# A change to a kernel

A Trainium2 kernel in raw Bass. Each change is traced through the code before it is run; then its result is given, and at the end why.

## The inputs

From the reference program:

~~~python
kernel_name = 'mk_gnn_ffn_d2_gnn_r8_6fffb8'
~~~

The reference program's inputs, by name, type and shape:

~~~text
x: float32 [6250, 256]
src: int32 [106250]
dst: int32 [106250]
edge_weight1: float32 [106250, 1]
L0_gnn_Wq: float32 [256, 256]
L0_gnn_Wk: float32 [256, 256]
L0_gnn_Wv: float32 [256, 256]
L0_gnn_Wp: float32 [256, 256]
L0_gnn_bp: float32 [256]
L0_gnn_ln1_g: float32 [256]
L0_gnn_ln1_b: float32 [256]
L0_gnn_ln2_g: float32 [256]
L0_gnn_ln2_b: float32 [256]
L0_gnn_W1: float32 [256, 1024]
L0_gnn_b1: float32 [1024]
L0_gnn_W2: float32 [1024, 256]
L0_gnn_b2: float32 [256]
L0_ffn_attention_mask: float32 [8, 1, 1, 512]
L0_ffn_wr: float32 [256, 1]
L0_ffn_br: float32 [1]
L0_ffn_w1: float32 [256, 1024]
L0_ffn_b1: float32 [1024]
L0_ffn_w2: float32 [1024, 256]
L0_ffn_b2: float32 [256]
L1_gnn_W: float32 [256, 256]
L1_gnn_a_src: float32 [8, 32]
L1_gnn_a_dst: float32 [8, 32]
L1_gnn_gamma: float32 [256]
L1_gnn_beta: float32 [256]
L1_ffn_router_w: float32 [8, 256]
L1_ffn_w1: float32 [8, 682, 256]
L1_ffn_w2: float32 [8, 256, 682]
L1_ffn_w3: float32 [8, 682, 256]
~~~

## The kernel

This version passes the check below. Parts that the changes do not touch are left out, as marked.

~~~python
from contextlib import ExitStack
import concourse.bass as bass
from concourse import mybir
F32 = mybir.dt.float32
I32 = mybir.dt.int32
BF16 = mybir.dt.bfloat16
ALU = mybir.AluOpType
ACT = mybir.ActivationFunctionType
AX = mybir.AxisListType
P = 128
N = 6250
D = 256
H = 8
# ... lines 14 to 16 left out
KC = D // P
BLOCKS = 50
NPAD = BLOCKS * P
LAST_BLOCK = (N - 1) // P
PAIRS = BLOCKS // 2
# ... lines 22 to 33 left out
AGG = D + H
HC = HD + 1
CH = 16
QU = 4
# ... lines 38 to 40 left out
QBANKS, SUM_BANKS = 3, 2
# ... lines 42 to 51 left out
EHALF = EH // 2
assert HALVES * U == CHUNKS_OF * CH
assert NPAD - N >= P and STEPS >= HALVES * U >= EDGE_TILES + LAST_BLOCK and HALVES % 2 == 0 and KEEP == int(0.5 * N) - 1
class Phase:
# ... lines 56 to 65 left out
    def sb(self, name, shape, dt=F32):
        return self.ctx.enter_context(self.nc.sbuf_tensor(f"{self.name}_{name}", shape, dt))
    def ps(self, name, shape, dt=F32):
        return self.ctx.enter_context(self.nc.psum_tensor(f"{self.name}_{name}", shape, dt))
    def sem(self, name):
        sem = self.ctx.enter_context(self.nc.semaphore(f"{self.name}_{name}"))
        self.sems.append(sem.num)
        return sem
    def sems_of_pool(self, name, count):
        return [self.nc.alloc_semaphore(f"{self.name}_{name}{i}") for i in range(count)]
# ... lines 76 to 79 left out
        self.eng, self.sem, self.n = eng, sem, 0
# ... lines 81 to 120 left out
        ps_t = [m.ps(f"ps_t{i}", [P, 512]) for i in range(3)]
        s_in, s_iota, s_set, s_cmp, s_pe, s_idx = (m.sem(x) for x in ("in", "iota", "set", "cmp", "pe", "idx"))
# ... lines 123 to 125 left out
        s_dst, s_src, s_bias = m.sems_of_pool("gathered", 3)
# ... lines 127 to 267 left out
def late(n, by):
    return not isinstance(n, int) or n >= by
# ... lines 270 to 298 left out
        tails, heads, tails_last = ps_tp[0:1, P:2 * P], ps_tp[0:1, 2 * P:3 * P], ps_tp[0:1, 3 * P:3 * P + H]
# ... lines 300 to 755 left out
        tails, heads, tails_last = ps_tp[0:1, P:2 * P], ps_tp[0:1, 2 * P:3 * P], ps_tp[0:1, 3 * P:3 * P + H]
        carries, shrinks = ps_c[:, 0:16], ps_c[:, 16:16 + H]
        s_set, s_made, s_gt, s_rt, s_sd, s_off, s_rs = (m.sem(k) for k in ("set", "made", "gt", "rt", "sd", "off", "rs"))
        s_sum, s_score, s_turned, s_runs, s_row, s_v, s_carry, s_less = (
            m.sem(k) for k in ("sum", "score", "turned", "runs", "row", "v", "carry", "less"))
# ... lines 761 to 1168 left out
class Count:
    def __init__(self, eng, sem, n, per):
        self.eng, self.sem, self.n, self.per, self.i = eng, sem, n, per, 0
    def step(self, ins):
        self.i += 1
        return ins.then_inc(self.sem, 1)
    def here(self):
        self.eng.wait_ge(self.sem, self.n * self.per + self.i)
    def then(self, ins):
        self.step(ins)
        self.here()
    def done(self):
        assert self.i == self.per, self.i
def rounds(eng, body, count=PAIRS, first=2):
    assert count % 2 == 1 and first % 2 == 0
    for n in range(first):
        body(n, n % 2, 2)
    with eng.Fori(first // 2, count // 2 - 1) as it:
        body(it * 2, 0, 2)
        body(it * 2 + 1, 1, 2)
    for left in (2, 1, 0):
        body(count - 1 - left, left % 2, left)
def pair_rows(dram, n):
    return dram.rearrange("(b p) d -> p b d", p=P)[:, bass.ds(n * 2, 2), :]
LN_STEPS = 5
def norm_begin(nc, c, stat, x, s_var):
    for b in range(2):
        c.step(nc.vector.bn_stats(stat[:, 6 * b:6 * b + 6], x[:, b, :]))
    c.here()
    c.eng.nop(nofuse=True)
    for b in range(2):
        c.step(nc.vector.bn_aggr(stat[:, 12 + 2 * b:14 + 2 * b], stat[:, 6 * b:6 * b + 6]))
    c.here()
    nc.vector.tensor_scalar(stat[:, 16:18], stat[:, 12:16].rearrange("p (b s) -> p b s", b=2)[:, :, 1],
                            LN_EPS, None, ALU.add).then_inc(s_var, 1)
def norm_end(nc, c, stat, out, x, s_rstd, k, per):
    c.eng.wait_ge(s_rstd, c.n * per + k + 1)
    for b in range(2):
        ins = nc.vector.tensor_scalar(out[:, b, :], x[:, b, :], stat[:, 12 + 2 * b:13 + 2 * b], stat[:, 18 + b:19 + b],
                                      ALU.subtract, ALU.mult)
    c.then(ins)
# ... lines 1210 to 1214 left out
def project_qkv(nc, g, qa):
    with Phase(nc, "qkv") as m:
        w = m.sb("w", [P, KC, 3 * D])
        x = m.sb("x", [P, 2, 2, D])
        xn = m.sb("xn", [P, 2, 2, D])
        xt = m.sb("xt", [P, 2, KC, 2, P])
        kv = m.sb("kv", [P, 2, 2, 2 * D])
        stat = m.sb("stat", [P, 2, 20])
        ps_t = [m.ps(f"ps_t{i}", [P, 2, KC, P]) for i in range(2)]
        ps_kv = [[m.ps(f"ps_kv{i}{b}", [P, 2 * D]) for b in range(2)] for i in range(2)]
        ps_q = [m.ps(f"ps_q{i}", [P, 2, D]) for i in range(2)]
        s_w, s_ln, s_var, s_rstd, s_t, s_xt, s_mm, s_out = (
            m.sem(k) for k in ("w", "ln", "var", "rstd", "t", "xt", "mm", "out"))
        s_x, s_xnst, s_kvst = ([m.sem(f"{k}{i}") for i in range(2)] for k in ("x", "xnst", "kvst"))
        s_blank = m.sem("blank")
        block = m.block()
        LN = LN_STEPS
        @block.sync
        def _(sp):
            def load(n, slot):
                sp.dma_start(x[:, slot], pair_rows(g.x, n)).then_inc(s_x[slot], 16)
# ... lines 1236 to 1239 left out
            def turn(n, slot, more):
                sp.wait_ge(s_ln, n * LN + LN)
                if more == 2:
                    load(n + 2, slot)
                sp.dma_start(pair_rows(g.norm, n), xn[:, slot]).then_inc(s_xnst[slot], 16)
                sp.wait_ge(s_out, n * 3 + 2)
                sp.dma_start(pair_rows(g.kv_rows, n), kv[:, slot]).then_inc(s_kvst[slot], 16)
# ... lines 1247 to 1252 left out
            def turn(n, slot, more):
                pool.wait_ge(s_var, n + 1)
                nc.gpsimd.tensor_tensor(stat[:, slot, 18:20], stat[:, slot, 16:18], g.minus_half[:], ALU.pow).then_inc(s_rstd, 1)
# ... lines 1256 to 1261 left out
            def turn(n, slot, more):
                c = Count(v, s_ln, n, LN)
                v.wait_ge(s_x[slot], (n + (2 - slot)) * 8)
                if late(n, 2):
                    v.wait_ge(s_xnst[slot], (n - slot) * 8)
                    v.wait_ge(s_t, n - 1)
                norm_pair(nc, c, stat[:, slot], xn[:, slot], x[:, slot], s_var, s_rstd, 0, 1)
                c.done()
            rounds(v, turn)
        @block.tensor
        def _(pe):
            def transposes(n, slot):
                pe.wait_ge(s_ln, n * LN + LN)
                if late(n, 2):
                    pe.wait_ge(s_xt, n - 1)
                for b in range(2):
                    for k in range(KC):
                        last = nc.tensor.transpose(ps_t[slot][:, b, k, :], xn[:, slot, b, k * P:(k + 1) * P], g.ident[:])
                last.then_inc(s_t, 1)
            transposes(0, 0)
            pe.wait_ge(s_w, 48)
            def turn(n, slot, more):
# ... lines 1284 to 1286 left out
                for b in range(2):
                    for k in range(KC):
                        last = nc.tensor.matmul(ps_kv[slot][b][:], xt[:, slot, k, b, :], w[:, k, 0:2 * D],
# ... lines 1290 to 1293 left out
                for b in range(2):
                    for k in range(KC):
                        last = nc.tensor.matmul(ps_q[slot][:, b, :], xt[:, slot, k, b, :], w[:, k, 2 * D:3 * D],
# ... lines 1297 to 1300 left out
        def _(act):
            def evac_xt(n, slot):
                act.wait_ge(s_t, n + 1)
                if late(n, 2):
                    act.wait_ge(s_mm, n * 3 - 3)
                nc.scalar.activation(xt[:, slot].rearrange("p k b n -> p b k n"), ps_t[slot][:], ACT.Copy).then_inc(s_xt, 1)
            evac_xt(0, 0)
            def turn(n, slot, more):
                if late(n, 2):
                    act.wait_ge(s_kvst[slot], (n - slot) * 8)
                for b in range(2):
                    act.wait_ge(s_mm, n * 3 + b + 1)
                    nc.scalar.activation(kv[:, slot, b, :], ps_kv[slot][b][:], ACT.Copy).then_inc(s_out, 1)
                if more:
                    evac_xt(n + 1, 1 - slot)
                act.wait_ge(s_mm, n * 3 + 3)
                nc.scalar.activation(qa[:, 1:BLOCKS + 1, 0:D][:, bass.ds(n * 2, 2), :], ps_q[slot][:], ACT.Copy).then_inc(s_out, 1)
# ... lines 1318 to 1324 left out
def attention_out(nc, g, acc):
    with Phase(nc, "att") as m:
# ... lines 1327 to 1335 left out
        stat = m.sb("stat", [P, 20])
        ps_t = [m.ps(f"ps_t{i}", [P, 2, KC, P]) for i in range(2)]
        ps_o = [m.ps(f"ps_o{i}", [P, 2, D]) for i in range(2)]
        s_rec = m.sem("rec")
        s_w, s_o, s_c, s_var, s_rstd, s_t, s_ot, s_mm = (
            m.sem(k) for k in ("w", "o", "c", "var", "rstd", "t", "ot", "mm"))
        s_x, s_st = ([m.sem(f"{k}{i}") for i in range(2)] for k in ("x", "st"))
# ... lines 1343 to 1349 left out
            def turn(n, slot, more):
                if late(n, 2):
                    sp.wait_ge(s_c, n * OUT - OUT)
                sp.dma_start(h0[:, slot], pair_rows(g.norm, n)).then_inc(s_x[slot], 16)
                if late(n, 1):
                    sp.wait_ge(s_c, n * OUT)
                    sp.dma_start(pair_rows(g.hidden, n - 1), h1[:, 1 - slot]).then_inc(s_st[1 - slot], 16)
# ... lines 1357 to 1363 left out
            def turn(n, slot, more):
                pool.wait_ge(s_var, n + 1)
                nc.gpsimd.tensor_tensor(stat[:, 18:20], stat[:, 16:18], g.minus_half[:], ALU.pow).then_inc(s_rstd, 1)
            rounds(pool, turn)
        @block.tensor
        def _(pe):
            pe.wait_ge(s_w, 64)
            def transposes(n, slot):
                pe.wait_ge(s_o, n * OPS + OPS)
                if late(n, 2):
                    pe.wait_ge(s_ot, n - 1)
                for b in range(2):
                    for k in range(KC):
                        last = nc.tensor.transpose(ps_t[slot][:, b, k, :], o[:, slot, b, k * P:(k + 1) * P], g.ident[:])
                last.then_inc(s_t, 1)
            transposes(0, 0)
            def turn(n, slot, more):
                pe.wait_ge(s_ot, n + 1)
                if late(n, 2):
                    pe.wait_ge(s_c, n * OUT - OUT)
                for b in range(2):
                    for k in range(KC):
                        last = nc.tensor.matmul(ps_o[slot][:, b, :], ot[:, slot, k, b, :], w[:, k, :],
                                                start=(k == 0), stop=(k == KC - 1))
                last.then_inc(s_mm, 1)
                if more:
                    transposes(n + 1, 1 - slot)
            rounds(pe, turn)
        @block.scalar
        def _(act):
            def turn(n, slot, more):
                act.wait_ge(s_t, n + 1)
                if late(n, 2):
                    act.wait_ge(s_mm, n - 1)
                nc.scalar.activation(ot[:, slot].rearrange("p k b n -> p b k n"), ps_t[slot][:], ACT.Copy).then_inc(s_ot, 1)
            rounds(act, turn)
        @block.vector
        def _(v):
            v.wait_ge(s_w, 64)
            by_head = acc.rearrange("p b (h c) -> p b h c", c=HC)
            inverse(nc, v, rec, by_head[:, :, :, HD], s_rec)
            def normalise(n, slot):
                c = Count(v, s_o, n, OPS)
                if late(n, 2):
                    v.wait_ge(s_t, n - 1)
# ... lines 1409 to 1414 left out
            def turn(n, slot, more):
                c = Count(v, s_c, n, OUT)
                wide = lambda i: vec[:, i, :].unsqueeze(1).to_broadcast([P, 2, D])
                v.wait_ge(s_mm, n + 1)
                v.wait_ge(s_x[slot], (n + (2 - slot)) * 8)
# ... lines 1420 to 1426 left out
                if late(n, 2):
                    v.wait_ge(s_st[slot], (n - slot) * 8)
# ... lines 1429 to 1431 left out
def ffn(nc, g, name, rows, w1, b1, w2, func, loads, vectors, outs, epilogue, per, norms=0, tokens=None):
    chunks = FF // P
    count = PAIRS if tokens is None else tokens.shape[1] // 2
    x_step = 8 if tokens is None else 16
    with Phase(nc, name) as m:
# ... lines 1437 to 1441 left out
        idx = m.sb("idx", [P, 2, 2], I32)
        xt = m.sb("xt", [P, 2, KC, 2 * P])
# ... lines 1444 to 1447 left out
        stat = m.sb("stat", [P, max(1, norms), 20])
        ps_t = m.ps("ps_t", [P, KC, 2, P])
        ps_h = [m.ps(f"ps_h{i}", [P, 2 * P]) for i in range(4)]
        ps_y = [m.ps(f"ps_y{i}", [P, 2, D]) for i in range(2)]
        s_w, s_c, s_var, s_rstd, s_t, s_xt, s_up, s_act, s_y = (
            m.sem(k) for k in ("w", "c", "var", "rstd", "t", "xt", "up", "act", "y"))
        s_l, s_st = ([m.sem(f"{k}{i}") for i in range(2)] for k in ("l", "st"))
        s_x = [m.sem(f"x{i}") for i in range(2)] if tokens is None else m.sems_of_pool("x", 2)
        s_idx = m.sem("idx")
# ... lines 1457 to 1459 left out
        def _(sp):
            def load(n, slot):
                if late(n, 2):
                    sp.wait_ge(s_t, n - 1)
                sp.dma_start(hx[:, slot], pair_rows(rows, n)).then_inc(s_x[slot], 16)
            if tokens is None:
                load(0, 0)
            sp.dma_start(wa[:], w1.rearrange("(k p) n -> p k n", p=P)).then_inc(s_w, 16)
            sp.dma_start(wb[:], w2.rearrange("(c p) n -> p c n", p=P)).then_inc(s_w, 16)
            with nc.allow_non_contiguous_dma(reason="a bias by partition"):
                sp.dma_start(ba[:], b1.rearrange("(c p) -> p c", p=P)).then_inc(s_w, 16)
            for i, r in enumerate(vectors):
                sp.dma_start(vec[:, i, :], spread(r, D)).then_inc(s_w, 16)
            def store(n, slot):
                sp.wait_ge(s_c, n * per + per)
                for i, r in enumerate(outs):
                    sp.dma_start(pair_rows(r, n), lout[:, slot, i]).then_inc(s_st[slot], 16)
            def turn(n, slot, more):
                if more and tokens is None:
                    load(n + 1, 1 - slot)
                if loads and late(n, 2):
                    sp.wait_ge(s_c, n * per - per)
                for i, r in enumerate(loads):
                    sp.dma_start(lin[:, slot, i], pair_rows(r, n)).then_inc(s_l[slot], 16)
                if late(n, 1):
                    store(n - 1, 1 - slot)
            rounds(sp, turn, count)
            store(count - 1, 0)
            sp.wait_ge(s_st[0], 16 * len(outs) * (count // 2 + 1))
            sp.wait_ge(s_st[1], 16 * len(outs) * (count // 2))
        @block.gpsimd
        def _(pool):
            def turn(n, slot, more):
                for k in range(norms):
                    pool.wait_ge(s_var, n * norms + k + 1)
                    nc.gpsimd.tensor_tensor(stat[:, k, 18:20], stat[:, k, 16:18], g.minus_half[:], ALU.pow).then_inc(s_rstd, 1)
            def gather(n, slot, more):
                if late(n, 2):
                    pool.wait_ge(s_t, n - 1)
                pool.wait_ge(s_idx, n + 1)
                pool.nop(nofuse=True)
                for b in range(2):
                    nc.gpsimd.indirect_dma_start(hx[:, slot, b, :], None, rows,
                                                 bass.IndirectOffsetOnAxis(idx[:, slot, b:b + 1], 0)).then_inc(s_x[slot], 16)
            if norms:
                rounds(pool, turn, count)
            if tokens is not None:
                rounds(pool, gather, count)
        @block.tensor
        def _(pe):
            def transposes(n, slot):
                pe.wait_ge(s_x[slot], (n + (2 - slot)) * x_step)
                if late(n, 1):
                    pe.wait_ge(s_xt, n)
                for b in range(2):
                    for k in range(KC):
                        last = nc.tensor.transpose(ps_t[:, k, b, :], hx[:, slot, b, k * P:(k + 1) * P], g.ident[:])
                last.then_inc(s_t, 1)
            transposes(0, 0)
            pe.wait_ge(s_w, 16 * nw)
            def turn(n, slot, more):
                pe.wait_ge(s_xt, n + 1)
                for c in range(chunks):
                    if late(n, 1) or c >= 4:
                        pe.wait_ge(s_act, n * chunks + c - 3)
                    for k in range(KC):
                        last = nc.tensor.matmul(ps_h[c % 4][:, :], wa[:, k, c * P:(c + 1) * P], xt[:, slot, k, :],
                                                start=(k == 0), stop=(k == KC - 1))
                    last.then_inc(s_up, 1)
# ... lines 1529 to 1532 left out
                for b in range(2):
                    for c in range(chunks):
                        if b == 0:
                            pe.wait_ge(s_act, n * chunks + c + 1)
                        last = nc.tensor.matmul(ps_y[slot][:, b, :], ht[:, slot, c, b * P:(b + 1) * P],
                                                wb[:, c, :], start=(c == 0), stop=(c == chunks - 1))
                last.then_inc(s_y, 1)
            rounds(pe, turn, count)
        @block.scalar
        def _(act):
            act.wait_ge(s_w, 16 * nw)
            def evac_xt(n, slot):
                act.wait_ge(s_t, n + 1)
                nc.scalar.activation(xt[:, slot, :, :], ps_t[:].rearrange("p k b n -> p k (b n)"), ACT.Copy).then_inc(s_xt, 1)
            def index(n, slot):
                if late(n, 2):
                    act.wait_ge(s_x[slot], (n - slot) * x_step)
                nc.scalar.activation(idx[:, slot], tokens[:, bass.ds(n * 2, 2)], ACT.Copy).then_inc(s_idx, 1)
            if tokens is not None:
                index(0, 0)
                index(1, 1)
            evac_xt(0, 0)
            def turn(n, slot, more):
                if tokens is not None and more == 2:
                    index(n + 2, slot)
                if late(n, 2):
                    act.wait_ge(s_y, n - 1)
# ... lines 1560 to 1563 left out
                if more:
                    evac_xt(n + 1, 1 - slot)
            rounds(act, turn, count)
        @block.vector
        def _(v):
            v.wait_ge(s_w, 16 * nw)
            def turn(n, slot, more):
                c = Count(v, s_c, n, per)
                v.wait_ge(s_y, n + 1)
                if loads:
                    v.wait_ge(s_l[slot], (n + (2 - slot)) * (8 * len(loads)))
                if late(n, 2):
                    v.wait_ge(s_st[slot], (n - slot) * (8 * len(outs)))
                epilogue(nc, g, c, n, ps_y[slot], [lin[:, slot, i] for i in range(len(loads))],
                         [vec[:, i, :] for i in range(len(vectors))], [tmp[:, i] for i in range(3)],
                         [lout[:, slot, i] for i in range(len(outs))], [stat[:, k] for k in range(norms)], s_var, s_rstd)
                c.done()
            rounds(v, turn, count)
def wide(row):
    return row.unsqueeze(1).to_broadcast([P, 2, D])
def after_graph(nc, g, c, n, y, loads, vecs, tmp, outs, stats, s_var, s_rstd):
# ... lines 1585 to 1589 left out
    norm_pair(nc, c, stats[0], u, t, s_var, s_rstd, 0, 2)
# ... lines 1591 to 1593 left out
    norm_pair(nc, c, stats[1], outs[1], z, s_var, s_rstd, 1, 2)
    c.then(nc.vector.tensor_tensor(outs[0], z, outs[1], ALU.add))
    c.then(nc.vector.tensor_tensor(t, outs[1], wide(wr), ALU.mult))
    c.then(nc.vector.tensor_reduce(g.weight[:, bass.ds(n * 2, 2)], t, AX.X, ALU.add))
def biased(nc, g, c, n, y, loads, vecs, tmp, outs, stats, s_var, s_rstd):
# ... lines 1599 to 1603 left out
def keep_top(nc, g):
    with Phase(nc, "top") as m:
        br = m.sb("br", [P, 1])
        bits = m.sb("bits", [P, BLOCKS], I32)
        sign = m.sb("sign", [P, BLOCKS], I32)
        half_i = m.sb("half_i", [P, BLOCKS], I32)
# ... lines 1610 to 1623 left out
        before = m.sb("before", [P, P])
        run = m.sb("run", [P, BLOCKS + 1])
        zero = m.sb("zero", [P, BLOCKS])
        ps = m.ps("ps", [P, 512])
        ps_r = m.ps("ps_r", [P, 2, BLOCKS])
# ... lines 1629 to 1642 left out
        def _(pe):
            with pe.Fori(0, counts) as i:
                pe.wait_ge(s_cnt, i + 1)
                nc.tensor.matmul(ps[:, 0:TRIES], ones[:], cnt[:], start=True, stop=True).then_inc(s_pe, 1)
# ... lines 1647 to 1651 left out
        def _(v):
# ... lines 1653 to 1660 left out
            w = g.weight[:].bitcast(I32)
# ... lines 1662 to 1675 left out
            def search(val, at, op, pred):
                for shift in range(HALF_BITS - DIGIT, -1, -DIGIT):
# ... lines 1678 to 1681 left out
                    ch.after(ts(passed[:], ps[:, 0:TRIES], need[:, 0:1], None, pred))
                    ch.after(nc.vector.tensor_reduce(digit[:], passed[:], AX.X, ALU.add))
                    ch.after(ts(digit[:], digit[:], float(1 << shift), None, ALU.mult))
                    ch.after(tt(thr[:, at:at + 1], thr[:, at:at + 1], digit[:], ALU.add))
            def above(val, at):
                ch.after(ts(hit[:, 0, :], val[:], thr[:, at:at + 1], None, ALU.is_gt))
                ch.after(tt(g.keep[:], g.keep[:], hit[:, 0, :], ALU.add))
                total()
                ch.after(tt(need[:], need[:], ps[:, 0:1], ALU.subtract))
            def among(val, at):
                ch.after(ts(t[:], val[:], thr[:, at:at + 1], None, ALU.is_equal))
            ch.after(nc.vector.memset(g.keep[:], 0.0))
            search(high, 0, ALU.is_ge, ALU.is_ge)
            above(high, 0)
            among(high, 0)
            ch.after(ts(low[:], low[:], 1.0, None, ALU.add))
            ch.after(tt(low[:], low[:], t[:], ALU.mult))
            ch.after(ts(low[:], low[:], -1.0, None, ALU.add))
            search(low, 1, ALU.is_ge, ALU.is_ge)
            above(low, 1)
            among(low, 1)
            ch.after(ts(same[:], t[:], -float(NPAD), float(NPAD), ALU.mult, ALU.add))
            ch.after(tt(same[:], same[:], g.node[:], ALU.add))
            search(same, 2, ALU.is_lt, ALU.is_lt)
            ch.after(ts(hit[:, 0, :], same[:], thr[:, 2:3], None, ALU.is_le))
            tt(g.keep[:], g.keep[:], hit[:, 0, :], ALU.add).then_inc(s_cnt, 1)
            assert done[0] == counts
            ch.after(nc.vector.memset(zero[:], 0.0))
            ch.after(nc.vector.memset(run[:], 0.0))
            v.wait_ge(s_pe, counts + 1)
            ch.after(nc.vector.tensor_tensor_scan(run[:, 1:BLOCKS + 1], zero[:], ps_r[:, 1, :], 0.0, ALU.add, ALU.add))
            ch.after(tt(t[:], run[:, 0:BLOCKS], ps_r[:, 0, :], ALU.add))
            ch.after(tt(g.kept_pos[:, 0], t[:], g.keep[:], ALU.mult))
            ch.after(nc.vector.tensor_copy(g.from_kept[:], g.kept_pos[:, 0]))
# ... lines 1716 to 1801 stand in the diff
                    nc.vector.tensor_tensor(att[:, i], w[:, :, 0:D], vec[:, i, :].unsqueeze(1).to_broadcast([P, KC, D]),
                                            ALU.mult).then_inc(s_fold, 1)
                for i in range(2):
# ... lines 1805 to 1867 stand in the diff
        vec = m.sb("vec", [P, 2, D])
        lin = m.sb("lin", [P, 2, 2, 2, D])
        rec = m.sb("rec", [P, BLOCKS, H])
        t = m.sb("t", [P, 2, 2, 2, D])
        elu = m.sb("elu", [P, 2, D])
        u = m.sb("u", [P, 2, D])
        z = m.sb("z", [P, 2, 2, D])
        low = m.sb("low", [P, 2, D])
        el = m.sb("el", [P, 2, 2, D])
        lout = m.sb("lout", [P, 2, 2, 2, D])
        xt = m.sb("xt", [P, 2, KC, 2, P])
        stat = m.sb("stat", [P, 2, 2, 24])
        ps_t = [m.ps(f"ps_t{i}", [P, 2, KC, P]) for i in range(2)]
        ps_l = [m.ps(f"ps_l{i}", [P, 2, EXPERTS]) for i in range(2)]
        s_rec = m.sem("rec")
        s_w, s_a, s_c, s_var, s_rstd, s_var2, s_rstd2, s_t, s_xt, s_mm, s_log, s_z, s_low, s_el, s_share, s_shift, s_x3, s_neg = (
            m.sem(k) for k in ("w", "a", "c", "var", "rstd", "var2", "rstd2", "t", "xt", "mm", "log", "z", "low", "el", "share", "shift", "x3", "neg"))
        s_norm, s_x2, s_st = ([m.sem(f"{k}{i}") for i in range(2)] for k in ("norm", "x2", "st"))
        block = m.block()
        PER_A, PER = 6, 6
        by_head = acc[:].rearrange("p b (h c) -> p b h c", c=HC)
        @block.sync
        def _(sp):
            sp.dma_start(w[:], g.router_t.rearrange("(k p) n -> p k n", p=P)).then_inc(s_w, 16)
            for i, a in enumerate((g.gamma, g.beta)):
                sp.dma_start(vec[:, i, :], spread(a, D)).then_inc(s_w, 16)
            def store(n, slot):
                sp.wait_ge(s_x3, n * 2 + 2)
                sp.dma_start(pair_rows(out, n), lout[:, slot, 0]).then_inc(s_st[slot], 16)
                sp.dma_start(pair_rows(g.x3n, n), lout[:, slot, 1]).then_inc(s_st[slot], 16)
            def turn(n, slot, more):
                if more == 2:
                    sp.wait_ge(s_a, n * PER_A + PER_A)
                    load_norm(n + 2, slot)
                if late(n, 1):
                    store(n - 1, 1 - slot)
                if more:
                    load_x2(n + 1, 1 - slot)
            def load_norm(n, slot):
                sp.dma_start(lin[:, slot, 0], pair_rows(g.norm, n)).then_inc(s_norm[slot], 16)
            def load_x2(n, slot):
                sp.dma_start(lin[:, slot, 1], pair_rows(g.x2, n)).then_inc(s_x2[slot], 16)
# ... lines 1910 to 1912 left out
            rounds(sp, turn)
            store(PAIRS - 1, 0)
            sp.wait_ge(s_st[0], 32 * (PAIRS // 2 + 1))
            sp.wait_ge(s_st[1], 32 * (PAIRS // 2))
        @block.gpsimd
        def _(pool):
            def share(n, slot):
                if late(n, 2):
                    pool.wait_ge(s_z, n - 1)
                nc.gpsimd.tensor_tensor(t[:, slot, 0].rearrange("p b (h d) -> p b h d", h=H), by_head[:, bass.ds(n * 2, 2), :, 0:HD],
                                        rec[:, bass.ds(n * 2, 2), :].unsqueeze(3).to_broadcast([P, 2, H, HD]), ALU.mult).then_inc(s_share, 1)
            def root(n, slot, k, variance, done):
                pool.wait_ge(variance, n + 1)
                nc.gpsimd.tensor_tensor(stat[:, slot, k, 18:20], stat[:, slot, k, 16:18], g.minus_half[:], ALU.pow).then_inc(done, 1)
            def shift(n, slot):
                nc.gpsimd.tensor_scalar(stat[:, slot, 1, 20:22], stat[:, slot, 1, 12:16].rearrange("p (b s) -> p b s", b=2)[:, :, 0], -1.0,
# ... lines 1929 to 1931 left out
                nc.gpsimd.tensor_tensor(stat[:, slot, 1, 22:24], stat[:, slot, 1, 20:22], stat[:, slot, 1, 18:20], ALU.mult).then_inc(s_shift, 1)
# ... lines 1933 to 1935 left out
            root(0, 0, 0, s_var, s_rstd)
            def turn(n, slot, more):
                if more:
                    root(n + 1, 1 - slot, 0, s_var, s_rstd)
                root(n, slot, 1, s_var2, s_rstd2)
                shift(n, slot)
                if more == 2:
                    share(n + 2, slot)
            rounds(pool, turn)
        @block.scalar
        def _(act):
# ... lines 1947 to 1953 left out
            def normed(n, slot):
                act.wait_ge(s_shift, n + 1)
                if late(n, 2):
                    act.wait_ge(s_t, n - 1)
                    act.wait_ge(s_st[slot], (n - slot) * 16)
                for b in range(2):
                    nc.scalar.activation(lout[:, slot, 1, b, :], lout[:, slot, 0, b, :], ACT.Identity, bias=stat[:, slot, 1, 22 + b:23 + b],
                                         scale=stat[:, slot, 1, 18 + b:19 + b]).then_inc(s_x3, 1)
            def router(n, slot):
                act.wait_ge(s_t, n + 1)
                if late(n, 2):
                    act.wait_ge(s_mm, n - 1)
                nc.scalar.activation(xt[:, slot].rearrange("p k b n -> p b k n"), ps_t[slot][:], ACT.Copy).then_inc(s_xt, 1)
                act.wait_ge(s_mm, n + 1)
                nc.scalar.activation(logits[:, bass.ds(n * 2, 2), :], ps_l[slot][:], ACT.Copy).then_inc(s_log, 1)
            exp(0, 0)
            def turn(n, slot, more):
                if more:
                    exp(n + 1, 1 - slot)
                normed(n, slot)
                router(n, slot)
            rounds(act, turn)
        @block.tensor
        def _(pe):
            pe.wait_ge(s_w, 48)
            def turn(n, slot, more):
                pe.wait_ge(s_x3, n * 2 + 2)
                if late(n, 2):
                    pe.wait_ge(s_xt, n - 1)
                for b in range(2):
                    for k in range(KC):
                        last = nc.tensor.transpose(ps_t[slot][:, b, k, :], lout[:, slot, 1, b, k * P:(k + 1) * P], g.ident[:])
                last.then_inc(s_t, 1)
                pe.wait_ge(s_xt, n + 1)
                if late(n, 2):
                    pe.wait_ge(s_log, n - 1)
                for b in range(2):
                    for k in range(KC):
                        last = nc.tensor.matmul(ps_l[slot][:, b, :], xt[:, slot, k, b, :], w[:, k, :],
                                                start=(k == 0), stop=(k == KC - 1))
                last.then_inc(s_mm, 1)
            rounds(pe, turn)
        @block.vector
        def _(v):
            v.wait_ge(s_w, 48)
# ... lines 1999 to 2001 left out
            def statistics(c, stats, x, s_var):
                norm_begin(nc, c, stats, x, s_var)
            def a_begin(n, slot):
                c = Count(v, s_a, n, PER_A)
# ... lines 2006 to 2008 left out
                statistics(c, stat[:, slot, 0], t[:, slot, 1], s_var)
                return c
            def a_end(c, n, slot):
                for b in range(2):
                    ins = stt(u[:, b, :], t[:, slot, 1, b, :], stat[:, slot, 0, 12 + 2 * b:13 + 2 * b], vec[:, 0, :], ALU.subtract, ALU.mult)
                c.step(ins)
                v.wait_ge(s_rstd, n + 1)
# ... lines 2016 to 2018 left out
                for b in range(2):
                    ins = stt(z[:, slot, b, :], u[:, b, :], stat[:, slot, 0, 18 + b:19 + b], vec[:, 1, :], ALU.mult, ALU.add)
                ins.then_inc(s_z, 1)
                c.done()
            def b_begin(n, slot):
                c = Count(v, s_c, n, PER)
                v.wait_ge(s_el, n + 1)
                c.then(stt(flat(elu[:]), flat(el[:, slot]), -1.0, flat(z[:, slot]), ALU.add, ALU.max))
                if late(n, 2):
                    v.wait_ge(s_st[slot], (n - slot) * 16)
# ... lines 2029 to 2031 left out
                statistics(c, stat[:, slot, 1], lout[:, slot, 0], s_var2)
                return c
            a_end(a_begin(0, 0), 0, 0)
            def turn(n, slot, more):
                if more:
                    a = a_begin(n + 1, 1 - slot)
                b_begin(n, slot).done()
                if more:
                    a_end(a, n + 1, 1 - slot)
            rounds(v, turn)
            v.wait_ge(s_log, PAIRS)
def route(nc, g, logits):
    with Phase(nc, "route") as m:
# ... lines 2045 to 2053 left out
        before = m.sb("before", [P, P])
# ... lines 2055 to 2059 left out
        cnt_i = m.sb("cnt_i", [P, X], I32)
# ... lines 2061 to 2067 left out
        ps_r = m.ps("ps_r", [P, 512])
        ps_o = m.ps("ps_o", [P, 512])
# ... lines 2070 to 2072 left out
        def _(sp):
            for e in range(EXPERTS):
                for i, t in enumerate((g.w1_t, g.w3_t)):
# ... lines 2076 to 2088 left out
        def _(pe):
# ... lines 2090 to 2093 left out
            nc.tensor.matmul(ps_o[:, 0:B * X], ones[:], flat, start=True, stop=True).then_inc(s_pe, 1)
        @block.vector
        def _(v):
# ... lines 2097 to 2106 left out
            ch.after(tt(e[:], logits[:], wide_x(mx[:]), ALU.subtract))
# ... lines 2108 to 2131 left out
            ch.after(nc.vector.tensor_copy(tot[:].rearrange("p b x -> p (b x)"), ps_o[:, 0:B * X]))
# ... lines 2133 to 2156 left out
def invert(nc, g, pos, values, tiles, outs):
# ... lines 2158 to 2160 left out
    with Phase(nc, g.next_name("inv")) as m:
# ... lines 2162 to 2168 left out
        ps = m.ps("ps", [P, 512])
        s_i, s_v, s_ready, s_mm = (m.sem(k) for k in ("i", "v", "ready", "mm"))
# ... lines 2171 to 2175 left out
        def _(pe):
            for n in range(parts):
                pe.wait_ge(s_ready, (n + 1) * (1 + len(values)))
                for b in range(part):
                    last = nc.tensor.matmul(ps[:, 0:len(values) * tiles], lanes[:, n % 2, b, :],
                                            marks[:, n % 2, b].rearrange("p q t -> p (q t)"),
                                            start=(n == 0 and b == 0), stop=(n == parts - 1 and b == part - 1))
                last.then_inc(s_mm, 1)
# ... lines 2184 to 2209 left out
def experts(nc, g, out):
    with Phase(nc, "moe") as m:
        w13, w2 = g.w13, g.w2_sb
        x = m.sb("x", [P, 2, D])
        idx = m.sb("idx", [P, 2], I32)
# ... lines 2215 to 2218 left out
        xt = m.sb("xt", [P, 2, KC, P])
# ... lines 2220 to 2227 left out
        s_xt, s_xtc, s_up, s_silu, s_mul, s_gt, s_gtc, s_y, s_yc = (
            m.sem(k) for k in ("xt", "xtc", "up", "silu", "mul", "gt", "gtc", "y", "yc"))
        s_idx = m.sem("idx")
        s_tokens = m.sem("tokens")
        s_x = m.sems_of_pool("x", 2)
# ... lines 2233 to 2238 left out
            def turn(n, slot, more):
                if late(n, 2):
                    pool.wait_ge(s_xt, n - 1)
                pool.wait_ge(s_idx, n + 1)
                pool.nop(nofuse=True)
                nc.gpsimd.indirect_dma_start(x[:, slot], None, g.x3n,
                                             bass.IndirectOffsetOnAxis(idx[:, slot:slot + 1], 0)).then_inc(s_x[slot], 16)
                if late(n, 3):
                    scatter(n - 3, 1 - slot, late(n, 4))
# ... lines 2248 to 2260 left out
        def _(pe):
# ... lines 2262 to 2265 left out
            def transposes(n, slot):
                pe.wait_ge(s_x[slot], (n + (2 - slot)) * 8)
                if late(n, 1):
                    pe.wait_ge(s_xtc, n)
                for k in range(KC):
                    last = nc.tensor.transpose(ps_x[:, k, :], x[:, slot, k * P:(k + 1) * P], g.ident[:])
                last.then_inc(s_xt, 1)
            def down(n, slot):
# ... lines 2274 to 2276 left out
                for c in range(EC):
# ... lines 2278 to 2280 left out
                    last = nc.tensor.matmul(ps_y[:], gt[0:size, c, :], w2[0:size, :, c, :][:, bass.ds(e, 1), :].rearrange("p a d -> p (a d)"),
# ... lines 2282 to 2285 left out
            def turn(n, slot, more):
                e = expert_of(n)
                pe.wait_ge(s_xtc, n + 1)
                for i in range(2):
                    for hf in range(2):
                        if late(n, 1):
                            pe.wait_ge(s_mul, n * 2 - 1 + hf)
                        for k in range(KC):
                            last = nc.tensor.matmul(ps_h[2 * i + hf][:, 0:EHALF], xt[:, slot, k, :],
# ... lines 2295 to 2302 left out
                for c in range(EC):
                    size = P if c < EC - 1 else rest
                    last = nc.tensor.transpose(ps_g[c // 4][0:size, c % 4, :], gl[:, slot, c * P:c * P + size], g.ident[:])
# ... lines 2306 to 2310 left out
        def _(act):
            def index(n, slot):
                if late(n, 2):
                    act.wait_ge(s_x[slot], (n - slot) * 8)
                nc.scalar.activation(idx[:, slot:slot + 1], tokens[:, bass.ds(n, 1)], ACT.Copy).then_inc(s_idx, 1)
# ... lines 2316 to 2318 left out
            def evac_xt(n, slot):
                act.wait_ge(s_xt, n + 1)
                nc.scalar.activation(xt[:, slot], ps_x[:], ACT.Copy).then_inc(s_xtc, 1)
# ... lines 2322 to 2359 left out
            def turn(n, slot, more):
                for hf in range(2):
                    v.wait_ge(s_silu, n * 2 + hf + 1)
                    v.wait_ge(s_up, n * 4 + hf + 3)
                    if late(n, 2):
                        v.wait_ge(s_gt, n * 2 - 2)
                    nc.vector.tensor_tensor(gl[:, slot, hf * EHALF:(hf + 1) * EHALF], ps_h[2 + hf][:, 0:EHALF],
                                            act_[:, hf * EHALF:(hf + 1) * EHALF], ALU.mult).then_inc(s_mul, 1)
# ... lines 2368 to 2421 left out
def program(nc, ins, out):
    g = Plan(ins)
    def dram(name, shape):
        return nc.dram_tensor(name, shape, F32).ap()
    g.norm, g.hidden, g.resid, g.x1n, g.x2, g.x3n = (
        dram(n, (NPAD, D)) for n in ("norm", "hidden", "resid", "x1n", "x2", "x3n"))
    g.kv_rows = dram("kv_rows", (NPAD, 2 * D))
    g.head_rows = dram("head_rows", (NPAD, AGG))
    g.run_starts, g.keeps = dram("run_starts", (STEPS, P + 1)), dram("keeps", (2, STEPS))
    g.feat = nc.dram_tensor("feat", (FEATS, STEPS, P), BF16).ap()
    g.kept_y = dram("kept_y", (KEPT_BLOCKS * P, D))
    with Phase(nc, "all") as top:
        g.ident, g.lane = top.sb("ident", [P, P]), top.sb("lane", [P, P])
        g.minus_half = top.sb("minus_half", [P, 2])
# ... lines 2436 to 2439 left out
        g.factor = top.sb("factor", [P, BLOCKS])
        g.kept_pos, g.kept_node = top.sb("kept_pos", [P, 1, BLOCKS]), top.sb("kept_node", [P, BLOCKS])
        g.from_kept, g.kept_tokens = top.sb("from_kept", [P, BLOCKS], I32), top.sb("kept_tokens", [P, KEPT_BLOCKS], I32)
# ... lines 2443 to 2458 left out
        with Phase(nc, "graph2") as m:
            s_dst = m.sb("s_dst", [P, BLOCKS, H])
# ... lines 2461 to 2476 left out
def kernel(**inputs):
# ... lines 2478 to 2498 left out
    ins, fed = {}, {}
    for k, shape in INPUTS.items():
# ... lines 2501 to 2503 left out
        ins[k] = nc.dram_tensor(f"in_{k}", shape, mybir.dt.from_np(a.dtype), kind="ExternalInput").ap()
# ... lines 2505 to 2508 left out
~~~

## The check

Each version is built for the chip and then run in the instruction-level simulator with its race detector on. The run must end, and the outputs must be finite and agree with the reference within bounds. A version can fail by a data race, a semaphore race, a deadlock, NaN or inf, wrong values, a read of memory that it has not written, or a refusal by the build. The simulator fills memory that was never written with NaN and refuses most reads of bytes that still belong to an earlier tile.

## Change 1, to the kernel above

~~~diff
--- before.py
+++ after.py
@@ -1716,86 +1716,92 @@
             ch.after(tt(g.kept_node[:], g.node[:], g.keep[:], ALU.mult))
             ch.after(tt(g.factor[:], g.weight[:], g.keep[:], ALU.mult))
 def project_heads(nc, g, s_dst):
+    ROWS, TURNED = 4, 3
     with Phase(nc, "hds") as m:
         w = m.sb("w", [P, KC, AGG + H])
         vec = m.sb("vec", [P, 2, D])
-        r = m.sb("r", [P, 2, 2, 2, D])
-        x2 = m.sb("x2", [P, 2, 2, D])
-        xn = m.sb("xn", [P, 2, 2, D])
-        xt = m.sb("xt", [P, 2, KC, 2, P])
+        r = m.sb("r", [P, ROWS, 2, 2, D])
+        x2 = m.sb("x2", [P, ROWS, 2, D])
+        xn = m.sb("xn", [P, ROWS, 2, D])
+        xt = m.sb("xt", [P, TURNED, KC, 2, P])
         hh = m.sb("hh", [P, 2, 2, AGG])
         att = m.sb("att", [P, 2, KC, D])
-        stat = m.sb("stat", [P, 2, 20])
-        idx = m.sb("idx", [P, 2, 2], I32)
-        ps_t = [m.ps(f"ps_t{i}", [P, 2, KC, P]) for i in range(2)]
+        stat = m.sb("stat", [P, ROWS, 20])
+        idx = m.sb("idx", [P, BLOCKS], I32)
+        ps_t = [m.ps(f"ps_t{i}", [P, 2, KC, P]) for i in range(TURNED)]
         ps_o = [m.ps(f"ps_o{i}", [P, 2, 512]) for i in range(2)]
-        s_w, s_ln, s_var, s_rstd, s_t, s_xt, s_mm, s_hh, s_fold = (
-            m.sem(k) for k in ("w", "ln", "var", "rstd", "t", "xt", "mm", "hh", "fold"))
-        s_idx, s_y = m.sem("idx"), m.sems_of_pool("y", 2)
-        s_x, s_xnst, s_hst = ([m.sem(f"{k}{i}") for i in range(2)] for k in ("x", "xnst", "hst"))
+        s_w, s_ln, s_var, s_rstd, s_t, s_xt, s_mm, s_hh, s_fold, s_idx = (
+            m.sem(k) for k in ("w", "ln", "var", "rstd", "t", "xt", "mm", "hh", "fold", "idx"))
+        s_y = m.sems_of_pool("y", ROWS)
+        s_x, s_st = ([m.sem(f"{k}{i}") for i in range(ROWS)] for k in ("x", "st"))
+        s_hst = [m.sem(f"hst{i}") for i in range(2)]
         block = m.block()
         LN = 1 + LN_STEPS
         @block.sync
         def _(sp):
-            def load(n, slot):
-                sp.dma_start(r[:, slot, 0], pair_rows(g.resid, n)).then_inc(s_x[slot], 16)
-            load(0, 0)
-            load(1, 1)
+            def load(n):
+                sp.dma_start(r[:, n % ROWS, 0], pair_rows(g.resid, n)).then_inc(s_x[n % ROWS], 16)
+            def store_heads(n):
+                sp.wait_ge(s_hh, n * 2 + 1)
+                sp.dma_start(pair_rows(g.head_rows, n), hh[:, n % 2]).then_inc(s_hst[n % 2], 16)
+            load(0)
+            load(1)
             sp.dma_start(w[:, :, 0:D], g.W.rearrange("(k p) n -> p k n", p=P)).then_inc(s_w, 16)
             for i, a in enumerate((g.a_src, g.a_dst)):
                 sp.dma_start(vec[:, i, :], spread(a.rearrange("h d -> (h d)"), D)).then_inc(s_w, 16)
-            def turn(n, slot, more):
+            load(2)
+            load(3)
+            for n in range(PAIRS):
                 sp.wait_ge(s_ln, n * LN + LN)
-                if more == 2:
-                    load(n + 2, slot)
-                sp.dma_start(pair_rows(g.norm, n), xn[:, slot]).then_inc(s_xnst[slot], 16)
-                sp.dma_start(pair_rows(g.x2, n), x2[:, slot]).then_inc(s_xnst[slot], 16)
-                if late(n, 1):
-                    store_heads(n - 1, 1 - slot)
-            def store_heads(n, slot):
-                sp.wait_ge(s_hh, n * 2 + 1)
-                sp.dma_start(pair_rows(g.head_rows, n), hh[:, slot]).then_inc(s_hst[slot], 16)
-            rounds(sp, turn)
-            store_heads(PAIRS - 1, 0)
-            for i, k in enumerate((PAIRS // 2 + 1, PAIRS // 2)):
-                sp.wait_ge(s_xnst[i], 32 * k)
-                sp.wait_ge(s_hst[i], 16 * k)
+                if n + ROWS < PAIRS:
+                    load(n + ROWS)
+                sp.dma_start(pair_rows(g.norm, n), xn[:, n % ROWS]).then_inc(s_st[n % ROWS], 16)
+                sp.dma_start(pair_rows(g.x2, n), x2[:, n % ROWS]).then_inc(s_st[n % ROWS], 16)
+                if n >= 2:
+                    store_heads(n - 2)
+            store_heads(PAIRS - 2)
+            store_heads(PAIRS - 1)
+            for i in range(ROWS):
+                sp.wait_ge(s_st[i], 32 * -(-(PAIRS - i) // ROWS))
+            for i in range(2):
+                sp.wait_ge(s_hst[i], 16 * -(-(PAIRS - i) // 2))
         @block.gpsimd
         def _(pool):
-            def gather(n, slot):
-                if late(n, 2):
-                    pool.wait_ge(s_ln, n * LN - LN)
-                pool.wait_ge(s_idx, n + 1)
-                pool.nop(nofuse=True)
+            def gather(n):
+                if n >= ROWS:
+                    pool.wait_ge(s_ln, (n - ROWS) * LN + LN)
                 for b in range(2):
-                    nc.gpsimd.indirect_dma_start(r[:, slot, 1, b, :], None, g.kept_y,
-                                                 bass.IndirectOffsetOnAxis(idx[:, slot, b:b + 1], 0)).then_inc(s_y[slot], 16)
-            gather(0, 0)
-            gather(1, 1)
-            def turn(n, slot, more):
+                    nc.gpsimd.indirect_dma_start(r[:, n % ROWS, 1, b, :], None, g.kept_y,
+                                                 bass.IndirectOffsetOnAxis(idx[:, n * 2 + b:n * 2 + b + 1], 0)).then_inc(s_y[n % ROWS], 16)
+            def root(n):
                 pool.wait_ge(s_var, n + 1)
-                nc.gpsimd.tensor_tensor(stat[:, slot, 18:20], stat[:, slot, 16:18], g.minus_half[:], ALU.pow).then_inc(s_rstd, 1)
-                if more == 2:
-                    gather(n + 2, slot)
-            rounds(pool, turn)
+                nc.gpsimd.tensor_tensor(stat[:, n % ROWS, 18:20], stat[:, n % ROWS, 16:18], g.minus_half[:], ALU.pow).then_inc(s_rstd, 1)
+            pool.wait_ge(s_idx, 1)
+            gather(0)
+            gather(1)
+            gather(2)
+            for n in range(PAIRS):
+                root(n)
+                if n + 3 < PAIRS:
+                    gather(n + 3)
         @block.vector
         def _(v):
-            def begin(n, slot):
-                c = Count(v, s_ln, n, LN)
-                v.wait_ge(s_x[slot], (n + (2 - slot)) * 8)
-                v.wait_ge(s_y[slot], (n + (2 - slot)) * 16)
-                if late(n, 2):
-                    v.wait_ge(s_xnst[slot], (n - slot) * 16)
-                    v.wait_ge(s_t, n - 1)
+            def begin(n):
+                c, at = Count(v, s_ln, n, LN), n % ROWS
+                v.wait_ge(s_x[at], (n // ROWS + 1) * 16)
+                v.wait_ge(s_y[at], (n // ROWS + 1) * 32)
+                if n >= ROWS:
+                    v.wait_ge(s_st[at], n // ROWS * 32)
                 for b in range(2):
-                    ins = nc.vector.scalar_tensor_tensor(x2[:, slot, b, :], r[:, slot, 1, b, :],
-                                                         g.factor[:, bass.ds(n * 2 + b, 1)], r[:, slot, 0, b, :],
-                                                         ALU.mult, ALU.add)
+                    ins = nc.vector.scalar_tensor_tensor(x2[:, at, b, :], r[:, at, 1, b, :], g.factor[:, n * 2 + b:n * 2 + b + 1],
+                                                         r[:, at, 0, b, :], ALU.mult, ALU.add)
                 c.then(ins)
-                norm_begin(nc, c, stat[:, slot], x2[:, slot], s_var)
+                norm_begin(nc, c, stat[:, at], x2[:, at], s_var)
                 return c
-            def end(c, slot):
-                norm_end(nc, c, stat[:, slot], xn[:, slot], x2[:, slot], s_rstd, 0, 1)
+            def end(c, n):
+                if n >= ROWS:
+                    v.wait_ge(s_t, n - ROWS + 1)
+                norm_end(nc, c, stat[:, n % ROWS], xn[:, n % ROWS], x2[:, n % ROWS], s_rstd, 0, 1)
                 c.done()
             def fold():
                 for i in range(2):
@@ -1805,63 +1811,61 @@
                     v.wait_ge(s_fold, i + 1)
                     nc.vector.tensor_reduce(w[:, :, D + i * H:D + (i + 1) * H], att[:, i].rearrange("p k (h d) -> p k h d", h=H),
                                             AX.X, ALU.add).then_inc(s_fold, 1)
-            end(begin(0, 0), 0)
             v.wait_ge(s_w, 48)
             fold()
-            def turn(n, slot, more):
-                if more:
-                    end(begin(n + 1, 1 - slot), 1 - slot)
-            rounds(v, turn)
+            begun = begin(0)
+            for n in range(PAIRS):
+                c = begun
+                if n + 1 < PAIRS:
+                    begun = begin(n + 1)
+                end(c, n)
         @block.tensor
         def _(pe):
-            def transposes(n, slot):
+            def transposes(n):
                 pe.wait_ge(s_ln, n * LN + LN)
-                if late(n, 2):
-                    pe.wait_ge(s_xt, n - 1)
+                if n >= TURNED:
+                    pe.wait_ge(s_xt, n - TURNED + 1)
                 for b in range(2):
                     for k in range(KC):
-                        last = nc.tensor.transpose(ps_t[slot][:, b, k, :], xn[:, slot, b, k * P:(k + 1) * P], g.ident[:])
+                        last = nc.tensor.transpose(ps_t[n % TURNED][:, b, k, :], xn[:, n % ROWS, b, k * P:(k + 1) * P], g.ident[:])
                 last.then_inc(s_t, 1)
-            transposes(0, 0)
-            pe.wait_ge(s_w, 48)
-            pe.wait_ge(s_fold, 4)
-            def turn(n, slot, more):
+            def project(n):
                 pe.wait_ge(s_xt, n + 1)
-                if late(n, 2):
+                if n >= 2:
                     pe.wait_ge(s_hh, n * 2 - 2)
                 for b in range(2):
                     for k in range(KC):
-                        last = nc.tensor.matmul(ps_o[slot][:, b, 0:AGG + H], xt[:, slot, k, b, :], w[:, k, :],
+                        last = nc.tensor.matmul(ps_o[n % 2][:, b, 0:AGG + H], xt[:, n % TURNED, k, b, :], w[:, k, :],
                                                 start=(k == 0), stop=(k == KC - 1))
                 last.then_inc(s_mm, 1)
-                if more:
-                    transposes(n + 1, 1 - slot)
-            rounds(pe, turn)
+            pe.wait_ge(s_w, 48)
+            pe.wait_ge(s_fold, 4)
+            transposes(0)
+            transposes(1)
+            for n in range(PAIRS):
+                project(n)
+                if n + 2 < PAIRS:
+                    transposes(n + 2)
         @block.scalar
         def _(act):
-            def evac_xt(n, slot):
+            def evac_xt(n):
                 act.wait_ge(s_t, n + 1)
-                if late(n, 2):
-                    act.wait_ge(s_mm, n - 1)
-                nc.scalar.activation(xt[:, slot].rearrange("p k b n -> p b k n"), ps_t[slot][:], ACT.Copy).then_inc(s_xt, 1)
-            def index(n, slot):
-                if late(n, 2):
-                    act.wait_ge(s_y[slot], (n - slot) * 16)
-                nc.scalar.activation(idx[:, slot], g.from_kept[:, bass.ds(n * 2, 2)], ACT.Copy).then_inc(s_idx, 1)
-            index(0, 0)
-            index(1, 1)
-            evac_xt(0, 0)
-            def turn(n, slot, more):
-                if more == 2:
-                    index(n + 2, slot)
+                if n >= TURNED:
+                    act.wait_ge(s_mm, n - TURNED + 1)
+                nc.scalar.activation(xt[:, n % TURNED].rearrange("p k b n -> p b k n"), ps_t[n % TURNED][:], ACT.Copy).then_inc(s_xt, 1)
+            def heads(n):
                 act.wait_ge(s_mm, n + 1)
-                if late(n, 2):
-                    act.wait_ge(s_hst[slot], (n - slot) * 8)
-                nc.scalar.activation(hh[:, slot], ps_o[slot][:, :, 0:AGG], ACT.Copy).then_inc(s_hh, 1)
-                nc.scalar.activation(s_dst[:, bass.ds(n * 2, 2), :], ps_o[slot][:, :, AGG:AGG + H], ACT.Copy).then_inc(s_hh, 1)
-                if more:
-                    evac_xt(n + 1, 1 - slot)
-            rounds(act, turn)
+                if n >= 2:
+                    act.wait_ge(s_hst[n % 2], n // 2 * 16)
+                nc.scalar.activation(hh[:, n % 2], ps_o[n % 2][:, :, 0:AGG], ACT.Copy).then_inc(s_hh, 1)
+                nc.scalar.activation(s_dst[:, n * 2:n * 2 + 2, :], ps_o[n % 2][:, :, AGG:AGG + H], ACT.Copy).then_inc(s_hh, 1)
+            nc.scalar.activation(idx[:], g.from_kept[:], ACT.Copy).then_inc(s_idx, 1)
+            evac_xt(0)
+            evac_xt(1)
+            for n in range(PAIRS):
+                heads(n)
+                if n + 2 < PAIRS:
+                    evac_xt(n + 2)
 def graph2_out(nc, g, acc, logits, out):
     with Phase(nc, "out2") as m:
         w = m.sb("w", [P, KC, EXPERTS])
~~~

### Trace

1. The hunks in order, all in `project_heads`:
 - Buffers: `r`, `x2`, `xn`, `stat` go from 2 to `ROWS`=4 slots, and `xt` and `ps_t` from 2 to `TURNED`=3. `idx` becomes `[P, BLOCKS]`.
 - Semaphores: `s_y`, `s_x` and the new `s_st` have 4 each, `s_hst` has 2, and `s_idx` joins the single ones.
 - Sync: unrolled loop, loads 4 ahead, head stores 2 behind.
 - GpSimd: `gather` runs 3 ahead, one `s_idx` wait, and the `nop(nofuse=True)` is gone.
 - Vector: `end(begin(n))` is split, so `begin(n + 1)` is issued before `end(c, n)`. `fold()` moves ahead of the first `begin`.
 - Tensor: transposes run 2 ahead over 3 banks.
 - Scalar: one index copy, `evac_xt` 2 ahead, `heads` as its own function.

2. PSUM space. `ps_t` is 2*2*128*4 = 2048 B, one bank, times 3. `ps_o` is 2*512*4 = 4096 B, two banks, times 2. The total is 7 of the 8 banks that the Trainium skill's PSUM page gives. Closed.

3. SBUF growth. `r` grows 8192 B, `x2` and `xn` 4096 B each, `xt` 2048 B, and `stat` and `idx` a few hundred, about 18 KiB in all. The persistent tensors of the outer phase are partly left out, so the total cannot be formed.

4. Loads and gathers. `s_x[at]` gains 16 per trip and the wait is `(n // ROWS + 1) * 16`: n=0 gives 16, n=13 gives 64, n=24 gives 112, which is the seventh use of slot 0. `s_y[at]` gains 2*16 per gather and the wait is 32 per use. Both match. The final `s_st` counts are 32*7 for slot 0 and 32*6 for slots 1 to 3, since 25 pairs split 7,6,6,6. `s_hst` ends at 16*13 and 16*12. These close.

5. Index. `idx` is written whole by one Scalar copy from `g.from_kept`, which `keep_top` writes, and `pool.wait_ge(s_idx, 1)` stands before the first gather. Index column `n * 2 + b` reaches 49 of 50. Whether dropping the `nop` matters to how that wait is attached is not settled by the printed lines; the semaphore wait itself is there.

6. Tensor and Scalar. `transposes(n)` for n=3 waits `s_xt >= 1`, the evacuation of n=0 from the same bank. `evac_xt(3)` waits `s_mm >= 1`, the projection that read `xt` slot 0. `project(2)` waits `s_hh >= 2`, both head copies of n=0. `heads(2)` waits `s_hst[0] >= 16`. All four name the previous user of the slot. The engine orders agree too: Tensor runs T0 T1 P0 T2 P1 T3, Scalar E0 E1 H0 E2 H1 E3.

7. Vector counter. `begin(n)` builds `Count(v, s_ln, n, LN)` with `LN = 1 + LN_STEPS` = 6. `here` is `wait_ge(self.sem, self.n * self.per + self.i)`, an absolute value that assumes all n earlier pairs have added their 6.
 Question: does that hold when `begin(1)` precedes `end(c, 0)`?

8. Increments of `s_ln` in `begin(0)`: `c.then(ins)` adds 1, two `bn_stats` add 2, two `bn_aggr` add 2. The closing `tensor_scalar` of `norm_begin` increments `s_var`, not `s_ln`. So `begin(0)` leaves `s_ln` = 5, and its own waits (1, 3, 5) pass. The sixth increment of pair 0 is `c.then(ins)` in `norm_end`, reached through `end(c, 0)`.

9. Next on the Vector queue, from the loop at n=0, comes `begun = begin(n + 1)`, that is `begin(1)`. Its data waits are `s_x[1] >= 16` and `s_y[1] >= 32`, both met by the initial load and `gather(1)`. Its two `scalar_tensor_tensor` run, and `c.then(ins)` brings `s_ln` to 6. `here` then waits `1 * 6 + 1` = 7.

10. Who could supply the seventh? Only Vector instructions issued through `Count` step `s_ln` in this phase; Sync, GpSimd and Tensor only wait on it. The missing increment lies in `end(c, 0)`, behind this wait on the same engine's stream. The Vector engine therefore waits on itself at 7 with 6 available, on every schedule. The assertion in `done` does not notice, because it counts per object (5+1 = 6) and not the shared semaphore.

11. The neighbouring phase is a useful contrast: `graph2_out` also splits begin and end, but its interleaved part counts on `s_c` while `a_begin`/`a_end` count on `s_a`, and `a_end` of one pair precedes the next `a_begin`. There is no such separation here.

12. Side effect of the same miscount. `s_ln` = 6 is what Sync (`sp.wait_ge(s_ln, n * LN + LN)` at n=0) and Tensor (`transposes(0)`) take as "pair 0 is normalised". That value comes from `begin(1)`'s first step, so both proceed before `norm_end` has written `xn` slot 0. The store to `g.norm` and the transpose read bytes this phase has not written. Earlier phases may have left written data at those addresses; the allocation order is partly left out. If the simulator refuses that read, it is met shortly before the stall becomes visible.

13. After that, Tensor's `transposes(1)` needs `s_ln >= 12`, Sync's n=1 needs 12, and `gather(4)` needs 6, which passes. `root(1)` needs `s_var >= 2`, produced at the end of `begin(1)` and so never. All engines end stuck.

14. Weighing. The stall at `s_ln >= 7` is certain and follows from printed lines alone. The early read of `xn` slot 0 is also certain to be issued, but whether it is refused depends on what those bytes held. The SBUF total is unknown. The forecast is a version that never ends: the Vector engine waits for a count it can only produce later in its own queue, with a refused read of unwritten `xn` as the second possibility.

Verdict before the run: it deadlocks (chance of passing: 2 in 100).

### Result

The version read memory that it had not written, or went out of bounds.

~~~text
RuntimeError: Attempt to read data for sbuf tensor hds_xn (id: 158) accessed memory that's potentially conflicting with
  - ffn2_ht (line 67, 
~~~

## Trying a fix

Step 12 found it, on the miscount of steps 9 and 10: `hds_xn` is the `xn` read early, and `ffn2_ht` the earlier tensor the cut message names. A repair must make `s_ln` count only finished `end` calls, so `begin` needs its own semaphore to keep the interleaving.

~~~diff
--- before.py
+++ after.py
@@ -1736,6 +1736,7 @@
         s_x, s_st = ([m.sem(f"{k}{i}") for i in range(ROWS)] for k in ("x", "st"))
         s_hst = [m.sem(f"hst{i}") for i in range(2)]
+        s_begun = m.sem("begun")
         block = m.block()
-        LN = 1 + LN_STEPS
+        LN = 1
         @block.sync
         def _(sp):
@@ -1788,5 +1789,5 @@
         def _(v):
             def begin(n):
-                c, at = Count(v, s_ln, n, LN), n % ROWS
+                c, at = Count(v, s_begun, n, LN_STEPS), n % ROWS
                 v.wait_ge(s_x[at], (n // ROWS + 1) * 16)
                 v.wait_ge(s_y[at], (n // ROWS + 1) * 32)
@@ -1798,6 +1799,7 @@
                 c.then(ins)
                 norm_begin(nc, c, stat[:, at], x2[:, at], s_var)
-                return c
-            def end(c, n):
+                c.done()
+            def end(n):
+                c = Count(v, s_ln, n, LN)
                 if n >= ROWS:
                     v.wait_ge(s_t, n - ROWS + 1)
@@ -1814,10 +1816,9 @@
             v.wait_ge(s_w, 48)
             fold()
-            begun = begin(0)
+            begin(0)
             for n in range(PAIRS):
-                c = begun
                 if n + 1 < PAIRS:
-                    begun = begin(n + 1)
-                end(c, n)
+                    begin(n + 1)
+                end(n)
         @block.tensor
         def _(pe):
~~~

`begin` makes 5 steps, equal to `LN_STEPS`, and `end` makes 1, so both `done` assertions hold. Every `s_ln` wait becomes n + 1 and follows `norm_end`; the Vector engine no longer waits on itself. One semaphore is added and no buffer. Risks that the first fault hid: `root(n + 1)` may raise `s_rstd` before Vector waits for pair n, resting on Pool order, and the dropped `nop`. A pass is likely. Chance of passing: 82 in 100.

The patched version passed the check.

The run confirms that the patch cures the fault: it passed, with `begin(n + 1)` still ahead of `end(n)` and no part of the change given up. The patched version was not run on a chip. "Every `s_ln` wait becomes n + 1" is false: `gather(n)` now waits for n - 3, because its count is `(n - ROWS) * LN + LN`. The run reported nothing on the `s_rstd` order or the dropped `nop`; neither was tested alone. "A repair must" is too strict: waits recounted for the interleaved order, with every count of `Count` on `s_ln`, would also do (not run), since `end(n)` then brings `s_ln` to `n * 6 + 11` for every pair but the last, and to 150 there.

## Why change 1 failed

The check refuses most reads of bytes that still belong to an earlier tile, and that rule decides the case; it comes from the check's own statement and the message. The message does not name the reader; by the code only the store to `g.norm` and the transpose read `xn` there. In the older kernel `end(begin(n + 1, 1 - slot), 1 - slot)` kept a pair's six steps together, so a full count meant a written `xn`. A chip would be harmed (not run): the readers would take stale bytes, and by the code the Vector engine would then wait on itself.

The trace in hindsight. Step 14 went wrong: it ranked the stall first because refusal "depends on what those bytes held". The check refuses most reads of bytes that still belong to an earlier tile, and by whose they are, so their contents do not decide it. Step 12 had already placed that read "shortly before the stall becomes visible", and that order was not used.

Step 13 also errs in "`gather(4)` needs 6, which passes". On GpSimd `gather(4)` follows `root(1)`, which needs `s_var >= 2`, so it is never reached.

The counts in steps 8 to 10 stand. The stall is real, but it shows only when no engine can go on, and the refused read ended the run first. The patched version has neither fault: the first wait of `begin(1)` on `s_begun` asks for 6, which its own first step supplies after the five of `begin(0)`. Step 5's open question about the removed `nop` is not this fault; the patched version passed without restoring it.

To carry over. When a pair's counted steps are split and the next pair's first part is moved between them, recount the shared semaphore for every engine that waits on it: a borrowed increment can release a reader early even where the same miscount also stalls the writer.
